# A change to a kernel

A Trainium2 kernel in raw Bass. Each change is traced through the code before it is run; then its result is given, and at the end why.

## The inputs

From the reference program:

~~~python
kernel_name = 'mk_seq_postln_d1_jaxref_r8_88bb48'
~~~

The reference program's inputs, by name, type and shape:

~~~text
L0_attn_X: float32 [8, 256, 256]
L0_attn_ln_g: float32 [256]
L0_attn_ln_b: float32 [256]
L0_attn_Wq: float32 [256, 256]
L0_attn_bq: float32 [256]
L0_attn_Wk: float32 [256, 256]
L0_attn_bk: float32 [256]
L0_attn_Wv: float32 [256, 256]
L0_attn_bv: float32 [256]
L0_attn_Wo: float32 [256, 256]
L0_attn_bo: float32 [256]
L0_ffn_gate_w: float32 [64, 256]
L0_ffn_gate_up_proj: float32 [64, 256, 192]
L0_ffn_down_proj: float32 [64, 96, 256]
L0_ffn_shared_gate_w: float32 [192, 256]
L0_ffn_shared_up_w: float32 [192, 256]
L0_ffn_shared_down_w: float32 [256, 192]
~~~

## The kernel

This version passes the check below. Parts that the changes do not touch are left out, as marked.

~~~python
from contextlib import ExitStack
import numpy as np
import concourse.bass as bass
from concourse import mybir
ALU = mybir.AluOpType
ACT = mybir.ActivationFunctionType
AX = mybir.AxisListType.X
F32 = mybir.dt.float32
BF16 = mybir.dt.bfloat16
U32 = mybir.dt.uint32
P = 128
D = 256
KD = D // P
NB = 8
S = 256
TILES = S // P
NT = NB * TILES
T = NB * S
NH = 16
DH = D // NH
HH = P // DH
E = 64
TOPK = 6
CAP = 64
FI = 96
SI = 2 * FI
NSLOT = E * CAP
NPAIR = E // 2
# ... lines 29 to 32 left out
STACK = 6 * DH
NEGMAX = 3
MASKED = -1e30
# ... lines 36 to 50 stand in the diff
            return ctx.enter_context(nc.sbuf_tensor(name, shape, dt))
        def sem(name):
            return ctx.enter_context(nc.semaphore(name))
        def sems(name, n):
            return [sem(f"{name}{i}") for i in range(n)]
        def dram(name, shape, dt=F32):
# ... lines 57 to 63 stand in the diff
        ones_bf = sb("ones_bf", [P, P], BF16)
        upper = sb("upper", [P, P], BF16)
# ... lines 66 to 72 stand in the diff
        wo = sb("wo", [P, NH // 4, D])
        wgate = sb("wgate", [P, KD, E + 2 * SI])
        wsd = sb("wsd", [FI, 2, D])
        cols = sb("cols", [P, 8])
        bias_row = sb("bias_row", [1, 2, D])
        bias_part = sb("bias_part", [1, 3, 2, D], BF16)
        bias_rest = sb("bias_rest", [1, 2, D])
        bias3 = sb("bias3", [3, 2, D], BF16)
        x_all = sb("x_all", [P, NT, D])
# ... lines 82 to 84 left out
        rstd1 = sb("rstd1", [P, TILES])
        xn = sb("xn", [P, TILES, D])
# ... lines 87 to 94 stand in the diff
        negmax_part = sb("negmax_part", [P, TILES, 3, NH], BF16)
        negmaxT = sb("negmaxT", [3 * NH, S], BF16)
        probs = sb("probs", [P, 2, 3 * 512])
        rowsum = sb("rowsum", [P, S])
        rinv = sb("rinv", [P, S])
        oT = sb("oT", [P, NH // 4, S])
        z = sb("z", [P, TILES, D])
# ... lines 102 to 105 left out
        row = sb("row", [P, 2, TILES, ROW])
# ... lines 107 to 113 left out
        left = sb("left", [P, TILES, E + SENT])
        chosen = sb("chosen", [P, TILES, E], BF16)
# ... lines 116 to 135 stand in the diff
        mv3 = sb("mv3", [P, 2, 2])
        ve3 = sb("ve3", [P, 2])
        rstd3 = sb("rstd3", [P, 4])
# ... lines 139 to 151 stand in the diff
        psG = [ctx.enter_context(nc.psum_tensor(f"psG{i}", [P, 512], F32)) for i in range(2)]
        qk_bank = [psG[1], psO[0]]
        peak_bank = [psM[0], psM[1], psE[0], psE[1]]
# ... lines 155 to 159 left out
        filled = sem("filled")
        x_in = sems("x_in", 3)
        consts = sem("consts")
        pool_step = sem("pool_step")
        setup_v = sem("setup_v")
        route_init = sem("route_init")
# ... lines 166 to 180 left out
        parts_out = sems("parts_out", 2)
        stack_in = sems("stack_in", 2)
# ... lines 183 to 188 left out
        score_ps = sem("score_ps")
        exp_done = sem("exp_done")
        pv_ps = sem("pv_ps")
# ... lines 192 to 211 left out
        sent = sems("sent", 2)
        h_silu = sem("h_silu")
        h_done = sem("h_done")
        hT_ps = sem("hT_ps")
        hT_done = sem("hT_done")
        sd_ps = sem("sd_ps")
# ... lines 218 to 224 stand in the diff
        gu_ps = sem("gu_ps")
        silu_done = sem("silu_done")
# ... lines 227 to 229 left out
        dn_ps = sem("dn_ps")
        eo_low = sem("eo_low")
        eo_high = sem("eo_high")
# ... lines 233 to 239 stand in the diff
        stats3_done = sem("stats3_done")
        mv3_done = sem("mv3_done")
# ... lines 242 to 245 left out
        out_out = sems("out_out", 4)
        def count(b, per, k):
            it, c = b
            v = per * c + k
            return v if it is None else it * (2 * per) + v
        def count_half(b, per, k):
            it, c = b
            v = per * (c // 2) + k
            return v if it is None else it * per + v
        def wait(eng, s, value):
            if isinstance(value, int) and value <= 0:
                return
            eng.wait_ge(s, value)
        def wait_alone(eng, s, value):
            if isinstance(value, int) and value <= 0:
                return
            eng.wait_ge(s, value)
            if not isinstance(value, int):
                eng.nop(nofuse=True)
        def later(b, n):
            return (b[0], b[1] + n)
        def par(b):
            return b[1] % 2
        def tile_of(b, t):
            return count(b, TILES, t)
        def run(eng, step):
            def at(it, i):
                step(*[(it, b) if 0 <= b < NB else None for b in (i + 1, i, i - 1, i - 2)])
            for i in range(-1, 2):
                at(None, i)
            with eng.Fori(0, 2) as it:
                for i in range(2, 4):
# ... lines 278 to 308 stand in the diff
            v = per * c + k
            return v if it is None else it * (WRING * per) + v
        def nth_slot(p, ring, per, k):
            it, c = p
            v = per * (c // ring) + k
            return v if it is None else it * (WRING // ring * per) + v
        block = ctx.enter_context(nc.Block())
        @block.sync
        def _(sp):
            x_rows = io["X"].rearrange("b (t p) d -> p (b t) d", p=P)
            sp.dma_start(x_all[:, 0:TILES], x_rows[:, 0:TILES]).then_inc(x_in[0], 16)
            sp.dma_start(cols[:], io["cols"]).then_inc(small_in, 16)
            sp.dma_start(bias_row[:], io["bias_row"]).then_inc(small_in, 16)
            for w, name, s in ((wq, "Wq", wq_in), (wk, "Wk", wkv_in), (wv, "Wv", wkv_in)):
                sp.dma_start(w[:], io[name].rearrange("(k p) n -> p k n", p=P)).then_inc(s, 16)
            sp.dma_start(x_all[:, TILES:2 * TILES], x_rows[:, TILES:2 * TILES]).then_inc(x_in[1], 16)
            sp.dma_start(wgate[:], io["Wgate"].rearrange("(k p) n -> p k n", p=P)).then_inc(weights_in, 16)
            sp.dma_start(wsd[:], io["Wsd"].rearrange("(k p) n -> p k n", p=FI)).then_inc(weights_in, 16)
            sp.wait_ge(setup_v, 1)
            wo_rows = io["Wo"].rearrange("(g j d) n -> j d g n", j=4, d=DH)
            for j in range(4):
                sp.dma_start(wo[32 * j:32 * j + DH], wo_rows[j]).then_inc(weights_in, 16)
            sp.dma_start(x_all[:, 2 * TILES:], x_rows[:, 2 * TILES:]).then_inc(x_in[2], 16)
            sp.wait_ge(bias_split, 5)
            for c in range(3):
                sp.dma_start(bias3[c:c + 1], bias_part[0:1, c]).then_inc(bias3_in, 16)
            def write_parts(b):
                wait_alone(sp, stack_in[par(b)], count_half(b, 16 * 12, 0))
# ... lines 337 to 342 stand in the diff
                src = parts_d[par(b)].rearrange("m c (d h) t -> m (c d) (h t)", h=HH)
                for m in range(2):
                    heads = slice(HH * m, HH * m + HH)
                    for part, (c0, n) in enumerate(COPIES):
                        sp.dma_start(qs[DH * c0:DH * (c0 + n), par(b), heads, :],
                                     src[m, 0:DH * n]).then_inc(stack_in[par(b)], 16)
                        sp.dma_start(ks[DH * c0:DH * (c0 + n), par(b), heads, :],
                                     src[2 + m, DH * part:DH * (part + 1)].unsqueeze(0).broadcast_to(
                                         (n, DH, HH * S))).then_inc(stack_in[par(b)], 16)
            def negmax_rows(b):
                wait_alone(sp, negmaxT_done, count(b, 1, 1))
                for c in range(3):
                    sp.dma_start(qs[STACK + c:STACK + c + 1, par(b)],
                                 negmaxT[NH * c:NH * (c + 1), :]).then_inc(negmax_in[par(b)], 16)
            def step(f, m, a, r):
                if m:
                    negmax_rows(m)
# ... lines 360 to 371 stand in the diff
                wait_alone(sp, eo_high, nth(p, 1, 1 - GRING))
# ... lines 373 to 399 stand in the diff
            for n in range(NT - 2, NT):
                sp.wait_ge(result_done, n + 1)
                sp.dma_start(out_rows[n], result[:, n % 4]).then_inc(out_out[n % 4], 16)
            for c in range(4):
                sp.wait_ge(out_out[c], 16 * NT // 4)
        @block.gpsimd
        def _(pool):
            g = nc.gpsimd
            def power_in(b):
                wait_alone(pool, mv1_done, count(b, TILES, TILES))
                g.tensor_scalar(ve1[:], mv1[:, :, 1], EPS, None, ALU.add).then_inc(ve1_done, 1)
                wait(pool, ve1_done, count(b, 1, 1))
                g.tensor_tensor(rstd1[:], ve1[:], neg_half[:], ALU.pow).then_inc(rstd1_done, 1)
            g.memset(zeros[:], 0.0).then_inc(pool_step, 1)
            g.memset(ident[:], 0.0).then_inc(pool_step, 1)
            g.memset(before[:], 1.0).then_inc(pool_step, 1)
            g.memset(upper[:], 0.0).then_inc(pool_step, 1)
            g.memset(neg_half[:], -0.5).then_inc(consts, 1)
            g.memset(ones_bf[:], 1.0).then_inc(consts, 1)
            g.memset(lower[:], 0.0).then_inc(pool_step, 1)
            pool.wait_ge(pool_step, 5)
            g.affine_select(ident[:], ident[:], [[-1, P]], ALU.not_equal, 1.0, base=0,
                            channel_multiplier=1).then_inc(consts, 1)
            g.affine_select(before[:], before[:], [[1, P]], ALU.is_gt, 0.0, base=0,
                            channel_multiplier=-1).then_inc(consts, 1)
            g.affine_select(upper[:], upper[:], [[-1, P]], ALU.is_ge, MASKED, base=0,
                            channel_multiplier=1).then_inc(consts, 1)
            g.affine_select(lower[:], lower[:], [[1, P]], ALU.is_ge, MASKED, base=0,
# ... lines 428 to 458 stand in the diff
            def power_mid(b):
                wait_alone(pool, mv2_done, count(b, TILES, TILES))
                g.tensor_scalar(ve2[:], mv2[:, :, 1], EPS, None, ALU.add).then_inc(ve2_done, 1)
                wait(pool, ve2_done, count(b, 1, 1))
                g.tensor_tensor(rstd2[:], ve2[:], neg_half[:], ALU.pow).then_inc(rstd2_done, 1)
# ... lines 464 to 471 stand in the diff
                for j in range(TOPK):
                    g.indirect_dma_start(
                        out=slots_d, out_offset=bass.IndirectOffsetOnAxis(
                            ap=slot_idx[:, par(b), t, j:j + 1], axis=0),
                        in_=row[:, par(b), t, :], in_offset=None, bounds_check=NSLOT - 1,
                        oob_is_err=False).then_inc(sent[par(b)], 16)
            def step(f, m, a, r):
# ... lines 479 to 489 left out
                if f and f[0] is None and f[1] == 2:
# ... lines 491 to 493 left out
            pool.wait_ge(filled, 16 * NB)
            def scatter(p):
                c = p[1] % GRING
# ... lines 497 to 505 stand in the diff
                pool.wait_ge(mv3_done, n + 1)
                g.tensor_scalar(ve3[:, i:i + 1], mv3[:, i, 1:2], EPS, None, ALU.add).then_inc(ve3_done, 1)
# ... lines 508 to 511 left out
        def _(act):
# ... lines 513 to 570 left out
            def step(f, m, a, r):
# ... lines 572 to 592 left out
                    part2(f, 1)
                if a:
# ... lines 595 to 609 stand in the diff
                wait(act, gu_ps, nth(p, 1, -1))
                s.copy(gxT[:, i].rearrange("p k q -> p (k q)"), psG[i][:, 0:D]).then_inc(gT_done, 1)
            def gates(p):
                i = p[1] % 2
                wait(act, gu_ps, nth(p, 1, 1))
                wait(act, hid_done, nth(p, 1, -1))
                s.activation(gate[:, i], psO[i][:, 0:FI], ACT.Silu).then_inc(silu_done, 1)
            def outputs_high(p):
                i, c = p[1] % 2, p[1] % GRING
                wait(act, dn_ps, nth(p, 1, 1))
                wait(act, eo_out[c], nth_slot(p, GRING, 16, 0))
                s.activation(eo[CAP:2 * CAP, c], psE[i][CAP:2 * CAP, 0:D], ACT.Copy,
                             scale=gx[CAP:2 * CAP, c, bass.ds(nth(p, 2, C_PROB + 1), 1)]).then_inc(eo_high, 1)
# ... lines 623 to 640 left out
        def _(dve):
            v = nc.vector
            def x_tiles(b, t=None):
                if t is None:
                    return x_all[:, bass.ds(tile_of(b, 0), TILES)]
                return x_all[:, bass.ds(tile_of(b, t), 1)].rearrange("p o d -> p (o d)")
            def stats_in(b):
                wait(dve, x_in[min(b[1], 2)], 16)
                for t in range(TILES):
                    v.bn_stats(stats1[:, t], x_tiles(b, t)).then_inc(stats1_done, 1)
                wait_alone(dve, stats1_done, count(b, TILES, TILES))
                for t in range(TILES):
                    v.bn_aggr(mv1[:, t], stats1[:, t]).then_inc(mv1_done, 1)
            stats_in((None, 0))
# ... lines 655 to 660 stand in the diff
            rest_row = bias_rest[:]
            v.tensor_copy(bias_part[:, 0], bias_row[:]).then_inc(bias_split, 1)
# ... lines 663 to 666 left out
            dve.wait_ge(bias_split, 3)
# ... lines 668 to 674 stand in the diff
            def norm_in(b):
                wait(dve, rstd1_done, count(b, 1, 1))
                wait(dve, xT_ps, count(b, 1, 0))
                for t in range(TILES):
                    v.tensor_scalar(xn[:, t], x_tiles(b, t), mv1[:, t, 0:1], rstd1[:, t:t + 1],
                                    ALU.subtract, ALU.mult).then_inc(xn_done, 1)
            def rest_of(b, i):
                for m in range(2):
                    mm = 2 * i + m
# ... lines 684 to 687 left out
            def part3(b, i):
                wait(dve, part2_done, count(b, 2, i + 1))
                two = slice(2 * i, 2 * i + 2)
                v.tensor_tensor(parts[:, two, 2], rest[:, two], parts[:, two, 1], ALU.subtract).then_inc(part3_done, 1)
# ... lines 692 to 739 left out
            def route_signals(b, done):
                def chained(ins):
                    done[0] += 1
                    ins.then_inc(route_step, 1)
                    wait_alone(dve, route_step, count(b, ROUTE_STEPS, done[0]))
                def loose(ins):
                    done[0] += 1
                    ins.then_inc(route_step, 1)
                return chained, loose
            def choose(b):
                r = row[:, par(b)]
                chained, loose = route_signals(b, [0])
# ... lines 752 to 763 left out
                chained(v.match_replace(left[:, 1], top8[:, 1], r[:, 1, C_PROB:C_SENT + SENT], -1.0))
                chained(v.tensor_scalar(chosen[:], left[:, :, 0:E], 0.0, None, ALU.is_lt))
                loose(v.tensor_tensor(earlier[:, 1], earlier[:, 0], chosen[:, 0], ALU.add))
            def read_ranks(b):
                _, loose = route_signals(b, [CHOOSE_STEPS])
                wait(dve, rank_ps, count(b, 1, 1))
                rank = psG[1][:, 0:TILES * E].rearrange("p (t e) -> p t e", t=TILES)
# ... lines 771 to 785 stand in the diff
                    if f[0] is not None or f[1] > 0:
# ... lines 787 to 791 left out
                if f and f[0] is None and f[1] == 0:
                    v.memset(ks[STACK:STACK + NEGMAX], 1.0).then_inc(setup_v, 1)
# ... lines 794 to 815 left out
                if f:
# ... lines 817 to 848 stand in the diff
                wait(dve, silu_done, nth(p, 1, 1))
                wait(dve, hidT_ps, nth(p, 1, -1))
                v.tensor_tensor(hid[:, i], psO[i][:, FI:2 * FI], gate[:, i], ALU.mult).then_inc(hid_done, 1)
            def hidden_T(p):
                i = p[1] % 2
                wait(dve, hidT_ps, nth(p, 1, 1))
                wait(dve, dn_ps, nth(p, 1, -1))
                v.tensor_copy(hidT[:, i], psM[i][0:FI, 0:P]).then_inc(hidT_done, 1)
            def outputs_low(p):
                i, c = p[1] % 2, p[1] % GRING
                wait(dve, dn_ps, nth(p, 1, 1))
                wait(dve, eo_out[c], nth_slot(p, GRING, 16, 0))
                v.tensor_scalar(eo[0:CAP, c], psE[i][0:CAP, 0:D],
                                gx[0:CAP, c, bass.ds(nth(p, 2, C_PROB), 1)], None, ALU.mult).then_inc(eo_low, 1)
            destinations((None, 0))
            hidden((None, 0))
            def pair(p):
# ... lines 866 to 870 left out
                if not last:
                    destinations(later(p, 1))
            pair_steps(dve, pair)
            def shift(n):
# ... lines 875 to 877 left out
                v.tensor_scalar(shift3[:, i:i + 1], mv3[:, i, 0:1], rstd3[:, n % 4:n % 4 + 1], -1.0, ALU.mult,
# ... lines 879 to 886 stand in the diff
                v.tensor_tensor(y[:, n % 4], psE[i][:, 0:D], half_sum[:, i], ALU.add).then_inc(y_done, 1)
                dve.wait_ge(y_done, n + 1)
# ... lines 889 to 893 left out
            shift(NT - 1)
# ... lines 895 to 901 stand in the diff
                for k in range(KD):
                    for t in range(TILES):
                        ins = nc.tensor.transpose(psM[0][:, k * S + t * P:k * S + (t + 1) * P],
                                                  xn[:, t, k * P:(k + 1) * P], ident[:])
                ins.then_inc(xT_ps, 1)
            def project(b, i, a, r):
                if i == 0:
# ... lines 909 to 912 left out
                    wait(pe, xnT_done, count(b, KD, KD))
# ... lines 914 to 920 left out
                for m in range(2):
                    for k in range(KD):
                        ins = mm(bank[:, m * S:(m + 1) * S], w[:, k, m * P:(m + 1) * P], xnT[:, k],
                                 start=k == 0, stop=k == KD - 1)
                ins.then_inc(qk_ps, 1)
            def values(b):
                wait(pe, rest_done, count(b, 4, 2))
                for t in range(TILES):
# ... lines 929 to 931 left out
                    ins = mm(psG[1][:, t * D:(t + 1) * D], ones_bf[0:3, :], bias3[:, 0], start=False, stop=True)
# ... lines 933 to 957 left out
            def negmax_T(b, a):
# ... lines 959 to 961 left out
                for t in range(TILES):
                    ins = nc.tensor.transpose(psO[1][0:3 * NH, t * P // 2:(t + 1) * P // 2].bitcast(BF16),
                                              negmax_part[:, t].rearrange("p c h -> p (c h)"), ident_bf[:])
                ins.then_inc(negmaxT_ps, 1)
            def scores(b, u):
                i = par(b)
                grp, j = divmod(u, 3)
                if u == 0:
                    wait(pe, negmax_in[i], count_half(b, 48, 48))
                wait(pe, exp_done, count(b, 12, max(u - 1, 0)))
# ... lines 972 to 978 stand in the diff
                   stop=True, skip_group_check=True).then_inc(score_ps, 1)
            def weighted(b, grp):
                i, bank = par(b), psO[grp % 2]
                if grp == 0:
                    wait(pe, vs_done, count(b, 1, 1))
                    if b[0] is not None or b[1] + 2 <= NB:
# ... lines 985 to 990 left out
                for j in range(4):
                    ins = mm(bank[32 * j:32 * j + 32, P:S], vs[:, i, 1, 4 * grp + j],
# ... lines 993 to 995 left out
            def out_project(b, t):
# ... lines 997 to 1004 left out
                ins = mm(out, ones_bf[0:3, :], bias3[:, 1], start=False, stop=True)
                if t == TILES - 1:
                    ins.then_inc(wo_ps, 1)
            def x1_T(b):
                wait(pe, x1_done, count(b, TILES, TILES))
                for k in range(KD):
                    for t in range(TILES):
                        ins = nc.tensor.transpose(psG[0][:, k * S + t * P:k * S + (t + 1) * P],
                                                  row[:, par(b), t, k * P:(k + 1) * P], ident[:])
                ins.then_inc(x1T_ps, 1)
            def gate_project(b, f, r):
# ... lines 1016 to 1020 left out
                for t in range(TILES):
                    for k in range(KD):
                        ins = mm(psG[1 - t][:, 0:E + 2 * SI], x1T[:, k, t * P:(t + 1) * P], wgate[:, k],
# ... lines 1024 to 1069 left out
                if a:
                    gate_project(a, f, r)
# ... lines 1072 to 1094 stand in the diff
            def rows_T(p):
                i, c = p[1] % 2, p[1] % GRING
                wait(pe, slots_in[c], nth_slot(p, GRING, 16, 16))
                wait(pe, gT_done, nth(p, 1, -1))
                for k in range(KD):
# ... lines 1100 to 1113 stand in the diff
                wait(pe, hid_done, nth(p, 1, 1))
# ... lines 1115 to 1126 stand in the diff
            rows_T((None, 1))
            gate_up((None, 0))
            def pair(p):
                last = p[0] is None and p[1] >= NPAIR - 2
                if not last:
                    rows_T(later(p, 2))
                hidden_T(p)
                if not (last and p[1] == NPAIR - 1):
                    gate_up(later(p, 1))
                down(p)
# ... lines 1137 to 1150 stand in the diff
    from concourse.bass_utils import run_bass_kernel_spmd
    a = {name: np.asarray(x) for name, x in inputs.items()}
    def by_feature(w):
        return w.reshape(-1, 2, HH, DH).transpose(0, 1, 3, 2).reshape(-1, D)
    def halves(x):
        return x.reshape(2, P).T
# ... lines 1157 to 1172 left out
    io = {name: nc.dram_tensor("in_" + name, x.shape, mybir.dt.from_np(x.dtype), kind="ExternalInput").ap()
          for name, x in arrays.items()}
    io["out"] = nc.dram_tensor("out", (NB, S, D), F32, kind="ExternalOutput").ap()
# ... lines 1176 to 1178 left out
~~~

## The check

Each version is built for the chip and then run in the instruction-level simulator with its race detector on. The run must end, and the outputs must be finite and agree with the reference within bounds. A version can fail by a data race, a semaphore race, a deadlock, NaN or inf, wrong values, a read of memory that it has not written, or a refusal by the build. The simulator fills memory that was never written with NaN and refuses most reads of bytes that still belong to an earlier tile. The race detector takes semaphore waits and drains, with what follows from them, as order. Queue order serves between TensorE's matmuls and transposes, except in the row-tile case below; on another engine it does not order a compute instruction's write after an earlier compute instruction's read, whatever the distance. It also counts as data races, when nothing orders them, two engines on one PSUM bank and 32-partition quadrant, reads included; two matmuls from different row tiles of one tiling mode into one bank and quadrant; and two Pool instructions in which different Q7 cores both read or both write the same 16 partitions, the cores being counted from each operand's start partition. A wait on an engine's compute instruction covers its earlier compute instructions. Most reads of SBUF or PSUM bytes last written under another tensor's name are refused, padding included.

## Change 1, to the kernel above

~~~diff
--- before.py
+++ after.py
@@ -36,15 +36,16 @@
 SENT = 2
 C_PROB = D
 C_SENT = C_PROB + E
-C_SLOT = C_SENT + SENT
-C_DEST = C_SLOT + 8
-ROW = C_DEST + 8
+C_TOKEN = C_SENT + SENT
+ROW = C_TOKEN + 1
 AWAY = 65536.0
 CHOOSE_STEPS = 11
 ROUTE_STEPS = 18
 WRING = 8
 GRING = 4
-RRING = 3
+EXTRA = 8
+SUMS = 4
+RRING = 4
 def moe_block_kernel(nc, io):
     with ExitStack() as ctx:
         def sb(name, shape, dt=F32):
@@ -57,7 +58,7 @@
             return nc.dram_tensor(name, shape, dt, kind="Internal").ap()
         parts_d = dram("parts_d", (2, 4, 3, P, S), BF16)
         slots_d = dram("slots_d", (NSLOT, ROW))
-        routed_d = dram("routed_d", (T * TOPK, D))
+        sums_d = dram("sums_d", (SUMS * T, D))
         ident = sb("ident", [P, P])
         ident_bf = sb("ident_bf", [P, P], BF16)
         before = sb("before", [P, P], BF16)
@@ -66,7 +67,7 @@
         lower = sb("lower", [P, P], BF16)
         slot_base = sb("slot_base", [P, TILES, E])
         neg_half = sb("neg_half", [P, TILES])
-        own_slot = sb("own_slot", [P, 1])
+        sum_base = sb("sum_base", [P, 2])
         wq = sb("wq", [P, KD, D])
         wk = sb("wk", [P, KD, D])
         wv = sb("wv", [P, KD, D])
@@ -87,8 +88,8 @@
         xnT = sb("xnT", [P, KD, S])
         parts = sb("parts", [P, 4, 3, S], BF16)
         rest = sb("rest", [P, 4, S])
-        qs = sb("qs", [STACK + NEGMAX, 2, NH, S], BF16)
-        ks = sb("ks", [STACK + NEGMAX, 2, NH, S], BF16)
+        qs = sb("qs", [P, 2, NH, S], BF16)
+        ks = sb("ks", [P, 2, NH, S], BF16)
         vs = sb("vs", [P, 2, TILES, NH, 2 * DH])
         negmax = sb("negmax", [P, TILES, NH])
         negmax_rest = sb("negmax_rest", [P, TILES, NH])
@@ -116,20 +117,17 @@
         earlier = sb("earlier", [P, TILES, E], BF16)
         kept = sb("kept", [P, TILES, E])
         slot = sb("slot", [P, TILES, E])
+        slots_of = sb("slots_of", [P, TILES, 8])
         away = sb("away", [P, TILES, 8])
         slot_idx = sb("slot_idx", [P, 2, TILES, 8], U32)
         hraw = sb("hraw", [P, NT, 2 * SI])
         wgu = sb("wgu", [P, WRING, 2, KD, 2 * FI])
         wdn = sb("wdn", [FI, WRING, 2, D])
         zeros = sb("zeros", [P, 4 * ROW])
-        h_gate = sb("h_gate", [P, 2, SI])
-        h = sb("h", [P, 2, SI])
-        hT = sb("hT", [FI, 2, 2, P])
+        hT = sb("hT", [FI, 2, TILES, 2, P])
         gate = sb("gate", [P, 2, FI])
         hid = sb("hid", [P, 2, FI])
         hidT = sb("hidT", [FI, 2, P])
-        match = sb("match", [P, 8])
-        found = sb("found", [P, 1])
         no_token = sb("no_token", [P, 1])
         dest_idx = sb("dest_idx", [P, GRING], U32)
         stats3 = sb("stats3", [P, 2, 6])
@@ -139,13 +137,27 @@
         shift3 = sb("shift3", [P, 2])
         attend_flat = probs[:].rearrange("p a b -> p (a b)")
         gx = attend_flat[:, 0:GRING * ROW].rearrange("p (c r) -> p c r", c=GRING)
+        h_flat = attend_flat[:, GRING * ROW:GRING * ROW + 4 * TILES * SI].rearrange(
+            "p (w i t n) -> p w i t n", w=2, i=2, t=TILES)
+        h_gate, h = h_flat[:, 0], h_flat[:, 1]
         eo = oT[:]
         gxT = z[:].rearrange("p i (k q) -> p i k q", k=KD)
         half_sum = xn[:]
         result = rest[:]
         weights_flat = wgu[:].rearrange("p n e k i -> p (n e k i)")
-        routed = weights_flat[:, 0:RRING * TOPK * D].rearrange("p (c j d) -> p c j d", c=RRING, j=TOPK)
-        y = weights_flat[:, RRING * TOPK * D:(RRING * TOPK + 4) * D].rearrange("p (c d) -> p c d", c=4)
+        sums = weights_flat[:, 0:RRING * SUMS * D].rearrange("p (c j d) -> p c j d", c=RRING, j=SUMS)
+        y = weights_flat[:, RRING * SUMS * D:(RRING * SUMS + 4) * D].rearrange("p (c d) -> p c d", c=4)
+        places = []
+        for n, flat in ((10, qs[:].rearrange("p a h t -> p (a h t)").bitcast(F32)),
+                        (4, parts[:].rearrange("p m c t -> p (m c t)").bitcast(F32)),
+                        (2, vs[:].rearrange("p a b h d -> p (a b h d)"))):
+            width = KD * 2 * FI
+            places += [flat[:, i * width:(i + 1) * width].rearrange("p (k i) -> p k i", k=KD) for i in range(n)]
+        wdn_extra = ks[:].rearrange("p a h t -> p (a h t)").bitcast(F32).rearrange("p (n e d) -> p n e d", e=2, d=D)
+        def gate_up_of(c, e):
+            return places[2 * c + e] if c < EXTRA else wgu[:, c % WRING, e]
+        def down_of(c):
+            return wdn_extra[0:FI, c] if c < EXTRA else wdn[:, c % WRING]
         psM = [ctx.enter_context(nc.psum_tensor(f"psM{i}", [P, 512], F32)) for i in range(2)]
         psE = [ctx.enter_context(nc.psum_tensor(f"psE{i}", [P, 512], F32)) for i in range(2)]
         psO = [ctx.enter_context(nc.psum_tensor(f"psO{i}", [P, 512], F32)) for i in range(2)]
@@ -218,7 +230,7 @@
         sh_done = sem("sh_done")
         dest_cols = sem("dest_cols")
         slots_in = sems("slots_in", GRING)
-        wexp_first = sem("wexp_first")
+        wexp_first = sems("wexp_first", EXTRA)
         wexp_in = sems("wexp_in", WRING)
         gT_ps = sem("gT_ps")
         gT_done = sem("gT_done")
@@ -233,7 +245,7 @@
         dest_step = sem("dest_step")
         dest_done = sem("dest_done")
         eo_out = sems("eo_out", GRING)
-        routed_in = sems("routed_in", RRING)
+        sums_in = sems("sums_in", RRING)
         half_ps = sem("half_ps")
         half_done = sem("half_done")
         y_done = sem("y_done")
@@ -278,31 +290,25 @@
                     at(it, i)
             for i in range(NB - 2, NB + 2):
                 at(None, i)
-        def tile_steps(eng, first, second):
-            def ahead(b, t):
-                first(*((b, 1) if t == 0 else (later(b, 1), 0)))
-                second(b, t)
-            first((None, 0), 0)
+        def seq_steps(eng, first, second):
+            first((None, 0))
             for c in range(2):
-                for t in range(TILES):
-                    ahead((None, c), t)
+                first((None, c + 1))
+                second((None, c))
             with eng.Fori(0, NB // 2 - 2) as it:
                 for c in (2, 3):
-                    for t in range(TILES):
-                        ahead((it, c), t)
-            for c in range(NB - 2, NB):
-                for t in range(TILES):
-                    if (c, t) == (NB - 1, TILES - 1):
-                        second((None, c), t)
-                    else:
-                        ahead((None, c), t)
+                    first((it, c + 1))
+                    second((it, c))
+            first((None, NB - 1))
+            second((None, NB - 2))
+            second((None, NB - 1))
         def pair_steps(eng, step):
-            for c in range(WRING):
+            for c in range(WRING + GRING):
                 step((None, c))
             with eng.Fori(0, NPAIR // WRING - 2) as it:
-                for c in range(WRING, 2 * WRING):
+                for c in range(WRING + GRING, 2 * WRING + GRING):
                     step((it, c))
-            for c in range(NPAIR - WRING, NPAIR):
+            for c in range(NPAIR - GRING, NPAIR):
                 step((None, c))
         def nth(p, per, k):
             it, c = p
@@ -337,6 +343,14 @@
                 wait_alone(sp, part3_done, count(b, 2, 2))
                 sp.dma_start(parts_d[par(b)].rearrange("m c p t -> p (m c) t"),
                              parts[:].rearrange("p m c t -> p (m c) t")).then_inc(parts_out[par(b)], 16)
+            gu_rows = io["gate_up"].rearrange("(n e) (k p) i -> n p e k i", e=2, p=P)
+            dn_rows = io["down"].rearrange("(n e) i d -> n i e d", e=2)
+            def load_weights(p, signal):
+                n, c = nth(p, 1, 0), p[1]
+                for e in range(2):
+                    sp.dma_start(gate_up_of(c, e), gu_rows[bass.ds(n, 1), :, e].rearrange(
+                        "o p k i -> p (o k) i")).then_inc(signal, 16)
+                sp.dma_start(down_of(c), dn_rows[bass.ds(n, 1)].rearrange("o i e d -> i (o e) d")).then_inc(signal, 16)
             def stack(b):
                 wait_alone(sp, parts_out[par(b)], count_half(b, 16, 16))
                 wait_alone(sp, score_ps, count(b, 12, -12))
@@ -360,12 +374,19 @@
                 if f:
                     write_parts(f)
                     stack(f)
+                if f and f[0] is None and f[1] == NB - 1:
+                    for c in range(EXTRA, EXTRA + WRING):
+                        load_weights((None, c), wexp_in[c % WRING])
             run(sp, step)
+            sp.wait_ge(score_ps, 12 * NB)
+            sp.wait_ge(pv_ps, 4 * NB)
+            for i in range(2):
+                sp.wait_ge(parts_out[i], 16 * NB // 2)
+            for c in range(EXTRA):
+                load_weights((None, c), wexp_first[c])
             for i in range(2):
                 sp.wait_ge(sent[i], 16 * CLEARS + 16 * 6 * TILES * NB // 2)
             slot_rows = slots_d.rearrange("(n p) r -> p n r", p=P)
-            gu_rows = io["gate_up"].rearrange("(n e) (k p) i -> n p e k i", e=2, p=P)
-            dn_rows = io["down"].rearrange("(n e) i d -> n i e d", e=2)
             def load_pair(p):
                 c = p[1] % GRING
                 wait_alone(sp, eo_low, nth(p, 1, 1 - GRING))
@@ -373,27 +394,21 @@
                 wait_alone(sp, dest_done, nth(p, 1, 1 - GRING))
                 sp.dma_start(gx[:, c], slot_rows[:, bass.ds(nth(p, 1, 0), 1)].rearrange(
                     "p o r -> p (o r)")).then_inc(slots_in[c], 16)
-            def load_weights(p):
-                c, n = p[1] % WRING, nth(p, 1, 0)
-                wait_alone(sp, dn_ps, nth(p, 1, 1 - WRING))
-                for e in range(2):
-                    sp.dma_start(wgu[:, c, e], gu_rows[bass.ds(n, 1), :, e].rearrange(
-                        "o p k i -> p (o k) i")).then_inc(wexp_in[c], 16)
-                sp.dma_start(wdn[:, c], dn_rows[bass.ds(n, 1)].rearrange("o i e d -> i (o e) d")).then_inc(
-                    wexp_in[c], 16)
             def load(p):
-                if p[1] >= WRING:
-                    load_weights(p)
                 load_pair(p)
+                if WRING + GRING <= p[1] < NPAIR - GRING:
+                    ahead = later(p, GRING)
+                    wait_alone(sp, dn_ps, nth(p, 1, 1 - GRING))
+                    load_weights(ahead, wexp_in[ahead[1] % WRING])
             pair_steps(sp, load)
             for c in range(GRING):
                 sp.wait_ge(eo_out[c], 16 * NPAIR // GRING)
-            routed_rows = routed_d.rearrange("(n p j) d -> n p j d", p=P, j=TOPK)
+            sum_rows = sums_d.rearrange("(j n p) d -> n p j d", j=SUMS, p=P)
             out_rows = io["out"].rearrange("b (t p) d -> (b t) p d", p=P)
             for n in range(NT):
                 c = n % RRING
-                wait_alone(sp, y_done, n - RRING + 1)
-                sp.dma_start(routed[:, c], routed_rows[n]).then_inc(routed_in[c], 16)
+                wait(sp, y_done, n - RRING + 1)
+                sp.dma_start(sums[:, c], sum_rows[n]).then_inc(sums_in[c], 16)
                 if n >= 2:
                     sp.wait_ge(result_done, n - 1)
                     sp.dma_start(out_rows[n - 2], result[:, (n - 2) % 4]).then_inc(out_out[(n - 2) % 4], 16)
@@ -428,31 +443,19 @@
                             channel_multiplier=-1).then_inc(consts, 1)
             g.iota(slot_base[:], [[0, TILES], [CAP, E]], base=1, channel_multiplier=0,
                    allow_small_or_imprecise_dtypes=True).then_inc(consts, 1)
-            g.iota(own_slot[:], [[0, 1]], base=1 - P, channel_multiplier=1,
-                   allow_small_or_imprecise_dtypes=True).then_inc(consts, 1)
             for i in range(2):
-                g.iota(row[:, i, :, C_DEST:C_DEST + 8], [[TOPK * P, TILES], [1, 8]],
-                       base=1 + (i - 2) * TOPK * S, channel_multiplier=TOPK,
+                g.iota(row[:, i, :, C_TOKEN], [[P, TILES]], base=1 + (i - 2) * S, channel_multiplier=1,
                        allow_small_or_imprecise_dtypes=True).then_inc(consts, 1)
             power_in((None, 0))
             slots_flat = slots_d.rearrange("(p n) r -> p (n r)", p=P)
-            routed_flat = routed_d.rearrange("(p n) d -> p (n d)", p=P)
-            routed_piece = T * TOPK // P * D // NB
+            sums_flat = sums_d.rearrange("(p n) d -> p (n d)", p=P)
+            piece = SUMS * T // P * D // NB
             blank = 4 * D
-            gu_rows = io["gate_up"].rearrange("(n e) (k p) i -> n p e k i", e=2, p=P)
-            dn_rows = io["down"].rearrange("(n e) i d -> n i e d", e=2)
             def background(b):
-                it, c = b
-                n = count(b, 1, 0)
-                for e in range(2):
-                    pool.dma_start(wgu[:, bass.ds(n, 1), e].rearrange("p o k i -> p (o k) i"),
-                                   gu_rows[bass.ds(n, 1), :, e].rearrange("o p k i -> p (o k) i")
-                                   ).then_inc(wexp_first, 16)
-                pool.dma_start(wdn[:, bass.ds(n, 1)].rearrange("p o e d -> p (o e) d"),
-                               dn_rows[bass.ds(n, 1)].rearrange("o i e d -> i (o e) d")).then_inc(wexp_first, 16)
-                pool.dma_start(routed_flat[:, bass.ds(n * routed_piece, routed_piece)].rearrange(
-                    "p (n w) -> p n w", w=blank), zeros[:, 0:blank].unsqueeze(1).broadcast_to(
-                        (P, routed_piece // blank, blank))).then_inc(filled, 16)
+                wait_alone(pool, stack_in[par(b)], count_half(b, 16 * 12, 16 * 12))
+                pool.dma_start(sums_flat[:, bass.ds(count(b, piece, 0), piece)].rearrange("p (n w) -> p n w", w=blank),
+                               zeros[:, 0:blank].unsqueeze(1).broadcast_to((P, piece // blank, blank))
+                               ).then_inc(filled, 16)
             def clear_slots(i):
                 for n in range(CLEARS * i, CLEARS * (i + 1)):
                     pool.dma_start(slots_flat[:, n * 4 * ROW:(n + 1) * 4 * ROW], zeros[:]).then_inc(sent[n % 2], 16)
@@ -464,8 +467,8 @@
             def dispatch(b, t):
                 if t == 0:
                     wait_alone(pool, sent[par(b)], count_half(b, 16 * 6 * TILES, 16 * CLEARS))
-                    dest = row[:, par(b), :, C_DEST:C_DEST + 8]
-                    g.tensor_scalar(dest, dest, float(2 * TOPK * S), None, ALU.add).then_inc(dest_cols, 1)
+                    token = row[:, par(b), :, C_TOKEN]
+                    g.tensor_scalar(token, token, float(2 * S), None, ALU.add).then_inc(dest_cols, 1)
                     wait_alone(pool, dest_cols, count(b, 1, 1))
                     wait_alone(pool, x1_done, count(b, TILES, TILES))
                     wait_alone(pool, route_step, count(b, ROUTE_STEPS, ROUTE_STEPS))
@@ -497,9 +500,12 @@
                 wait_alone(pool, eo_low, nth(p, 1, 1))
                 wait_alone(pool, eo_high, nth(p, 1, 1))
                 wait_alone(pool, dest_done, nth(p, 1, 1))
-                g.indirect_dma_start(out=routed_d, out_offset=bass.IndirectOffsetOnAxis(
+                if p[1] >= 2:
+                    q = later(p, -2)
+                    wait_alone(pool, eo_out[q[1] % GRING], nth_slot(q, GRING, 16, 16))
+                g.indirect_dma_start(out=sums_d, out_offset=bass.IndirectOffsetOnAxis(
                     ap=dest_idx[:, c:c + 1], axis=0), in_=eo[:, c], in_offset=None,
-                    bounds_check=T * TOPK - 1, oob_is_err=False).then_inc(eo_out[c], 16)
+                    bounds_check=SUMS * T - 1, oob_is_err=False, compute_op=ALU.add).then_inc(eo_out[c], 16)
             pair_steps(pool, scatter)
             for n in range(NT):
                 i = n % 2
@@ -595,15 +601,15 @@
                     gate_out(a)
             run(act, step)
             act.wait_ge(hraw_done, NT)
-            def shared(b, t):
-                wait(act, h_done, count(b, TILES, t - 1))
-                s.activation(h_gate[:, t], hraw[:, bass.ds(tile_of(b, t), 1), 0:SI].rearrange("p o n -> p (o n)"),
+            def shared(b):
+                wait(act, h_done, count(b, 1, -1))
+                s.activation(h_gate[:, par(b)], hraw[:, bass.ds(tile_of(b, 0), TILES), 0:SI],
                              ACT.Silu).then_inc(h_silu, 1)
-            def shared_T(b, t):
-                wait(act, hT_ps, count(b, TILES, t + 1))
-                wait(act, sd_ps, count(b, TILES, t - 1))
-                s.copy(hT[:, t].rearrange("p c q -> p (c q)"), psM[t][0:FI, 0:2 * P]).then_inc(hT_done, 1)
-            tile_steps(act, shared, shared_T)
+            def shared_T(b):
+                wait(act, hT_ps, count(b, 1, 1))
+                wait(act, sd_ps, count(b, 1, -1))
+                s.copy(hT[:, par(b)].rearrange("p t c q -> p (t c q)"), psM[par(b)][0:FI, :]).then_inc(hT_done, 1)
+            seq_steps(act, shared, shared_T)
             def rows_T(p):
                 i = p[1] % 2
                 wait(act, gT_ps, nth(p, 1, 1))
@@ -655,6 +661,10 @@
             v.memset(wo[:], 0.0).then_inc(setup_v, 1)
             v.memset(vs[:], 1.0).then_inc(setup_v, 1)
             v.memset(earlier[:], 0.0).then_inc(route_init, 1)
+            for i in range(2):
+                for e in range(2):
+                    v.memset(sum_base[CAP * e:CAP * (e + 1), i:i + 1], float((2 * i + e) * T - 1)).then_inc(
+                        route_init, 1)
             v.memset(row[:, :, :, C_SENT:C_SENT + SENT], 2.0).then_inc(rank_read, 1)
             dve.wait_ge(small_in, 32)
             v.tensor_scalar(cols[:, 4:6], cols[:, 4:6], Q_SCALE, None, ALU.mult).then_inc(setup_v, 1)
@@ -668,7 +678,7 @@
             v.tensor_tensor(rest_row, rest_row, bias_part[:, 1], ALU.subtract).then_inc(bias_split, 1)
             dve.wait_ge(bias_split, 4)
             v.tensor_copy(bias_part[:, 2], rest_row).then_inc(bias_split, 1)
-            dve.wait_ge(consts, 10)
+            dve.wait_ge(consts, 9)
             v.tensor_copy(ident_bf[:], ident[:]).then_inc(setup_v, 1)
             dve.wait_ge(wq_in, 16)
             v.tensor_scalar(wq[:], wq[:], Q_SCALE, None, ALU.mult).then_inc(setup_v, 1)
@@ -771,15 +781,14 @@
                 loose(v.scalar_tensor_tensor(kept[:], rank, float(CAP), chosen[:], ALU.is_lt, ALU.mult))
                 v.tensor_tensor(slot[:], rank, slot_base[:], ALU.add).then_inc(rank_read, 1)
             def place(b):
-                r = row[:, par(b)]
                 chained, loose = route_signals(b, [CHOOSE_STEPS + 1])
                 wait_alone(dve, rank_read, count(b, 1, 2))
                 loose(v.tensor_tensor(earlier[:, 0], earlier[:, 1], chosen[:, 1], ALU.add))
                 chained(v.tensor_tensor(slot[:], slot[:], kept[:], ALU.mult))
-                loose(v.max(r[:, 0, C_SLOT:C_SLOT + 8], slot[:, 0]))
-                chained(v.max(r[:, 1, C_SLOT:C_SLOT + 8], slot[:, 1]))
-                chained(v.tensor_scalar(away[:], r[:, :, C_SLOT:C_SLOT + 8], 0.0, AWAY, ALU.is_equal, ALU.mult))
-                loose(v.scalar_tensor_tensor(slot_idx[:, par(b)], r[:, :, C_SLOT:C_SLOT + 8], -1.0, away[:],
+                loose(v.max(slots_of[:, 0], slot[:, 0]))
+                chained(v.max(slots_of[:, 1], slot[:, 1]))
+                chained(v.tensor_scalar(away[:], slots_of[:], 0.0, AWAY, ALU.is_equal, ALU.mult))
+                loose(v.scalar_tensor_tensor(slot_idx[:, par(b)], slots_of[:], -1.0, away[:],
                                              ALU.add, ALU.add))
             def step(f, m, a, r):
                 if f:
@@ -817,32 +826,29 @@
                     rest_of(f, 1)
                     part3(f, 0)
                     part3(f, 1)
-            dve.wait_ge(route_init, 1)
+            dve.wait_ge(route_init, 5)
             dve.wait_ge(rank_read, 1)
             run(dve, step)
             dve.wait_ge(x1_kept, NB)
-            def shared(b, t):
-                wait(dve, h_silu, count(b, TILES, t + 1))
-                wait(dve, hT_ps, count(b, TILES, t - 1))
-                v.tensor_tensor(h[:, t], h_gate[:, t],
-                                hraw[:, bass.ds(tile_of(b, t), 1), SI:2 * SI].rearrange("p o n -> p (o n)"),
+            def shared(b):
+                wait(dve, h_silu, count(b, 1, 1))
+                wait(dve, hT_ps, count(b, 1, -1))
+                v.tensor_tensor(h[:, par(b)], h_gate[:, par(b)], hraw[:, bass.ds(tile_of(b, 0), TILES), SI:2 * SI],
                                 ALU.mult).then_inc(h_done, 1)
-            def shared_out(b, t):
-                wait(dve, sd_ps, count(b, TILES, t + 1))
-                v.tensor_tensor(x_tiles(b, t), psE[t][:, 0:D], x_tiles(b, t), ALU.add).then_inc(sh_done, 1)
-            tile_steps(dve, shared, shared_out)
+            def shared_out(b):
+                wait(dve, sd_ps, count(b, 1, 1))
+                v.tensor_tensor(x_tiles(b), psE[par(b)][:].rearrange("p (t d) -> p t d", t=TILES), x_tiles(b),
+                                ALU.add).then_inc(sh_done, 1)
+            seq_steps(dve, shared, shared_out)
             def destinations(p):
                 c = p[1] % GRING
                 wait_alone(dve, slots_in[c], nth_slot(p, GRING, 16, 16))
-                v.tensor_scalar(own_slot[:], own_slot[:], float(P), None, ALU.add).then_inc(dest_step, 1)
-                wait_alone(dve, dest_step, nth(p, 3, 1))
-                v.scalar_tensor_tensor(match[:], gx[:, c, C_SLOT:C_SLOT + 8], own_slot[:], gx[:, c, C_DEST:C_DEST + 8],
-                                       ALU.is_equal, ALU.mult, accum_out=found[:]).then_inc(dest_step, 1)
-                wait_alone(dve, dest_step, nth(p, 3, 2))
-                v.tensor_scalar(no_token[:], found[:], 0.0, AWAY, ALU.is_equal, ALU.mult).then_inc(dest_step, 1)
-                wait_alone(dve, dest_step, nth(p, 3, 3))
+                v.tensor_scalar(no_token[:], gx[:, c, C_TOKEN:C_TOKEN + 1], 0.0, AWAY, ALU.is_equal,
+                                ALU.mult).then_inc(dest_step, 1)
+                wait_alone(dve, dest_step, nth(p, 1, 1))
                 wait_alone(dve, eo_out[c], nth_slot(p, GRING, 16, 0))
-                v.scalar_tensor_tensor(dest_idx[:, c:c + 1], found[:], -1.0, no_token[:], ALU.add,
+                v.scalar_tensor_tensor(dest_idx[:, c:c + 1], gx[:, c, C_TOKEN:C_TOKEN + 1],
+                                       sum_base[:, p[1] % 2:p[1] % 2 + 1], no_token[:], ALU.add,
                                        ALU.add).then_inc(dest_done, 1)
             def hidden(p):
                 i = p[1] % 2
@@ -879,8 +885,8 @@
                                 ALU.mult).then_inc(shift3_done, 1)
             for n in range(NT):
                 i, c = n % 2, n % RRING
-                dve.wait_ge(routed_in[c], 16 * (n // RRING + 1))
-                v.reduce_sum(half_sum[:, i], routed[:, c, 3:].rearrange("p j d -> p d j"), AX).then_inc(half_done, 1)
+                dve.wait_ge(sums_in[c], 16 * (n // RRING + 1))
+                v.tensor_tensor(half_sum[:, i], sums[:, c, 2], sums[:, c, 3], ALU.add).then_inc(half_done, 1)
                 dve.wait_ge(half_done, n + 1)
                 dve.wait_ge(half_ps, n + 1)
                 wait(dve, result_done, n - 3)
@@ -895,7 +901,7 @@
         @block.tensor
         def _(pe):
             mm = nc.tensor.matmul
-            pe.wait_ge(consts, 10)
+            pe.wait_ge(consts, 9)
             def transpose_in(b):
                 wait(pe, xn_done, count(b, TILES, TILES))
                 wait(pe, peak_read, count(b, 12, -12))
@@ -972,7 +978,7 @@
                 for n in range(2 if j < 2 else 4):
                     h_, width, q0 = (4 * grp + 2 * j + n, S, 0) if j < 2 else (4 * grp + n, P, P)
                     keys = slice(0, P) if j < 2 else slice(P, S)
-                    mm(psE[u % 2][:, n * width:(n + 1) * width], ks[:, i, h_, keys], qs[:, i, h_, q0:S],
+                    mm(psE[u % 2][:, n * width:(n + 1) * width], ks[0:STACK + NEGMAX, i, h_, keys], qs[0:STACK + NEGMAX, i, h_, q0:S],
                        start=n == 0, stop=False, skip_group_check=True)
                 out = psE[u % 2][:].rearrange("p (h q) -> p h q", h=2 if j < 2 else 4)[:, :, 0:P]
                 mm(out, ident_bf[:], lower[:].unsqueeze(1).broadcast_to((P, 2 if j < 2 else 4, P)), start=False,
@@ -1072,23 +1078,25 @@
             run(pe, step)
             pe.wait_ge(peak_read, 12 * NB)
             pe.wait_ge(exp_done, 12 * NB)
-            def shared_T(b, t):
-                wait(pe, h_done, count(b, TILES, t + 1))
-                wait(pe, hT_done, count(b, TILES, t - 1))
-                for c in range(2):
-                    ins = nc.tensor.transpose(psM[t][0:FI, c * P:(c + 1) * P], h[:, t, c * FI:(c + 1) * FI],
-                                              ident[:])
+            def shared_T(b):
+                wait(pe, h_done, count(b, 1, 1))
+                wait(pe, hT_done, count(b, 1, -1))
+                for t in range(TILES):
+                    for c in range(2):
+                        ins = nc.tensor.transpose(psM[par(b)][0:FI, (2 * t + c) * P:(2 * t + c + 1) * P],
+                                                  h[:, par(b), t, c * FI:(c + 1) * FI], ident[:])
                 ins.then_inc(hT_ps, 1)
-            def shared_down(b, t):
-                wait(pe, hT_done, count(b, TILES, t + 1))
-                wait(pe, sh_done, count(b, TILES, t - 1))
-                for c in range(2):
-                    ins = mm(psE[t][:, 0:D], hT[:, t, c], wsd[:, c], start=c == 0, stop=c == 1)
+            def shared_down(b):
+                wait(pe, hT_done, count(b, 1, 1))
+                wait(pe, sh_done, count(b, 1, -1))
+                for t in range(TILES):
+                    for c in range(2):
+                        ins = mm(psE[par(b)][:, t * D:(t + 1) * D], hT[:, par(b), t, c], wsd[:, c], start=c == 0,
+                                 stop=c == 1)
                 ins.then_inc(sd_ps, 1)
-            tile_steps(pe, shared_T, shared_down)
-            pe.wait_ge(wexp_first, 48 * WRING)
-            pe.wait_ge(hT_done, NT)
-            pe.wait_ge(sh_done, NT)
+            seq_steps(pe, shared_T, shared_down)
+            pe.wait_ge(hT_done, NB)
+            pe.wait_ge(sh_done, NB)
             pe.wait_ge(route_step, ROUTE_STEPS * NB)
             pe.wait_ge(hraw_done, NT)
             pe.wait_ge(oT_done, 4 * NB)
@@ -1100,14 +1108,17 @@
                     ins = nc.tensor.transpose(psG[i][:, k * P:(k + 1) * P], gx[:, c, k * P:(k + 1) * P], ident[:])
                 ins.then_inc(gT_ps, 1)
             def gate_up(p):
-                i, c = p[1] % 2, p[1] % WRING
-                wait(pe, wexp_in[c], nth_slot(p, WRING, 48, 0))
+                i, c = p[1] % 2, p[1]
+                if c < EXTRA:
+                    pe.wait_ge(wexp_first[c], 48)
+                else:
+                    wait(pe, wexp_in[c % WRING], nth_slot(p, WRING, 48, 0))
                 wait(pe, gT_done, nth(p, 1, 1))
                 wait(pe, hid_done, nth(p, 1, -1))
                 for k in range(KD):
                     for e in range(2):
                         ins = mm(psO[i][CAP * e:CAP * (e + 1), 0:2 * FI], gxT[:, i, k, CAP * e:CAP * (e + 1)],
-                                 wgu[:, c, e, k], start=k == 0, stop=k == KD - 1)
+                                 gate_up_of(c, e)[:, k], start=k == 0, stop=k == KD - 1)
                 ins.then_inc(gu_ps, 1)
             def hidden_T(p):
                 i = p[1] % 2
@@ -1115,12 +1126,12 @@
                 wait(pe, hidT_done, nth(p, 1, -1))
                 nc.tensor.transpose(psM[i][0:FI, 0:P], hid[:, i], ident[:]).then_inc(hidT_ps, 1)
             def down(p):
-                i, c = p[1] % 2, p[1] % WRING
+                i, c = p[1] % 2, p[1]
                 wait(pe, hidT_done, nth(p, 1, 1))
                 wait(pe, eo_low, nth(p, 1, -1))
                 wait(pe, eo_high, nth(p, 1, -1))
                 for e in range(2):
-                    ins = mm(psE[i][CAP * e:CAP * (e + 1), 0:D], hidT[:, i, CAP * e:CAP * (e + 1)], wdn[:, c, e],
+                    ins = mm(psE[i][CAP * e:CAP * (e + 1), 0:D], hidT[:, i, CAP * e:CAP * (e + 1)], down_of(c)[:, e],
                              start=True, stop=True)
                 ins.then_inc(dn_ps, 1)
             rows_T((None, 0))
@@ -1137,14 +1148,14 @@
             pair_steps(pe, pair)
             for n in range(NT):
                 i, c = n % 2, n % RRING
-                pe.wait_ge(routed_in[c], 16 * (n // RRING + 1))
+                pe.wait_ge(sums_in[c], 16 * (n // RRING + 1))
                 wait(pe, y_done, n - 1)
                 if n < 2:
                     pe.wait_ge(eo_low, NPAIR)
                     pe.wait_ge(eo_high, NPAIR)
                 mm(psE[i][:, 0:D], ident[:], x_all[:, n], start=True, stop=False)
-                for j in range(3):
-                    ins = mm(psE[i][:, 0:D], ident[:], routed[:, c, j], start=False, stop=j == 2)
+                for j in range(2):
+                    ins = mm(psE[i][:, 0:D], ident[:], sums[:, c, j], start=False, stop=j == 1)
                 ins.then_inc(half_ps, 1)
 def kernel(**inputs):
     import concourse.bacc as bacc
~~~

### Trace

1. Hunks in order.
- Constants: `C_TOKEN` replaces `C_SLOT`/`C_DEST`, `ROW` becomes 323; `EXTRA`=8, `SUMS`=4, `RRING`=4.
- Buffers: `sums_d` for `routed_d`; `sum_base`, `slots_of` added; `qs`, `ks` widened to 128 partitions; `hT` doubled; `h_gate`, `h` become views of `probs`; `places` and `wdn_extra` are views of `qs`, `parts`, `vs`, `ks`.
- Semaphores: `wexp_first` becomes eight, `sums_in` four.
- Loops: `seq_steps` replaces `tile_steps`; `pair_steps` is re-split.
- SP: weight loads move here. Pool: token iota, fill of `sums_d`, accumulating scatter.
- ACT, DVE, PE: shared expert per sequence, shorter `destinations`, four sums at the end; `consts` target 9, `route_init` target 5.

2. Space and view sizes. `qs` holds 2*16*256 bf16 = 4096 fp32; ten places of 384 take 3840. `parts` holds 1536 fp32, exactly four places. `vs` holds 2048, two places take 768. That is 16 places for 8 pairs. `ks` gives 4096 = 8*2*256. `probs` has 3072: `gx` takes 4*323 = 1292 and `h_flat` 1536, ending at 2828. `wgu` has 6144: `sums` takes 4096 and `y` ends at 5120. SBUF shrinks: `h_gate` and `h` free 3072 bytes, `hT` adds 2048. Views keep the parent tensor's name, so reads find bytes under the right name.

3. Constants count. neg_half, ones_bf, ident, before, upper, lower, slot_base make 7, and two token iotas make 9. The waits say 9. `route_init` receives 1 + 4 = 5, as waited.

4. Token values. The iota gives 1 + (i-2)*256 + 128t + p; the add of 512 at dispatch gives token+1 for sequence i on its first use, and 512 more on each later use. The add is behind `sent[par(b)]`, so the scatters of b-2 have read the row. Correct.

5. `pair_steps` by hand: c=0..11, then two trips of 12..19 (n = 12..19, 20..27), then 28..31. All 32 pairs occur once.

6. Weight loads. Pairs 8..15 go to `wgu[c % 8]` at f=7 and raise each `wexp_in` to 48. In the loop, p=12 with it=0 loads pair 16 into slot 0 after `dn_ps` reaches 9, so pair 8 has been consumed. The last trip n=27 loads 31 after `dn_ps` 24, which covers pair 23 in slot 7. `gate_up` at c=8 waits for 48*1; at c=16 for 96; at (1,20), n=28, for 96+48 = 144, its third load of slot 4. Pairs below 8 wait for `wexp_first[c]` 48, from three DMAs. Each view choice depends on c, and c < 8 only outside the loop.

7. Are `qs`, `ks`, `vs`, `parts` free when pairs 0..7 land? SP waits for `score_ps` 96, `pv_ps` 32 and 64 on each `parts_out`. `scores` is the last printed reader of `qs`/`ks`, `weighted` of `vs`. For `parts`, the outgoing DMA follows `part3_done`, which covers DVE's earlier reads. The increment lines of `pv_ps` are left out; four groups per sequence match `oT_done` 4*NB. The score matmul keeps 99 rows by its slices.

8. `h_gate` on top of `probs`: could ACT overwrite probabilities that PE still reads? ACT first passes `act.wait_ge(hraw_done, NT)`. The last `hraw` needs the last gate projection, which needs `x1_done`, which follows the attention of that sequence. DVE's `h` write follows `h_silu`. `gx` DMAs follow all `sent`, which need `x1_done` too.

9. `seq_steps`: first 0; first 1, second 0; first 2, second 1; loop trips first 3..6 and second 2..5; then first 7, second 6, second 7. Semaphore values at b=2: ACT waits `h_done` 1, so h_gate[0] has been read; DVE waits `h_silu` 3 and `hT_ps` 1; PE waits `hT_done` 1 for psM[0], and `sh_done` 1 for psE[0]. Each is met by b=0's work, already issued, so no cycle appears. The banks alternate by parity, so PE and the readers are kept apart by these waits.

10. PSUM flags. Two groups share psE[par(b)], columns 0:256 and 256:512. The second `start` clears bits of the bank, but the first group is complete by then; the Trainium skill's PSUM page says that only bits, not data, are cleared. Four transposes of 128 fill 512 columns.

11. `place`: the two maxes write `slots_of`; the chained second max is waited for before `away`. The next sequence's max comes after chained waits that cover the old `slot_idx` read. Eighteen steps remain.

12. `destinations` loses the `own_slot` step, whose wait used to cover the previous `found` reader. Does anything now order the `no_token` write of p+1 after the `dest_idx` read of p? `slots_in` does not. But `hidden_T(p)` is issued after `destinations(p)`, raises `hidT_done`, PE's `down(p)` waits on it, and `outputs_low(p)` waits `dn_ps` p+1. The wait on `hidT_done` covers DVE's earlier instructions, `dest_idx(p)` included. The body of `pair` is left out, but it ends with `destinations(later(p, 1))`, so both calls come earlier. Ordered.

13. Index arithmetic. token+1 + (2i+e)*2048 - 1 is row j*T + token with j = 2i+e, at most 8191. An empty slot reads 0 and gets at least 65535, past `bounds_check`. All are exact in fp32.

14. Accumulation. The DMA page of the Trainium skill warns that a repeated destination in one DMA, or two accumulates in flight on the same bytes, loses additions. Within one DMA the halves go to different j, and a token holds one slot per expert. Pairs p and p+1 differ in i. Pair p waits for p-2: c=12 waits `eo_out[2]` at 16*2+16 = 48, third use of that slot (2, 6, 10); it=1 adds 32. Pair p-2 itself waited for p-4, so the chain holds. The issuer is Pool, which is what accumulation needs.

15. Zeros first: piece = 2048, eight pieces cover 16384 per partition, and Pool waits `filled` 128. The new wait in `background` asks `stack_in` for 192 per sequence of that parity, twelve DMAs of 16, which matches `write_parts`. Could it block Pool ahead of a result that the stack needs? The Pool step's order is in lines left out, so this stays open; nothing printed shows a cycle.

16. Tail. Row (j n p) matches token n*128+p. SP refills `sums[c]` at n after `y_done` n-3, so tile n-4 was read by DVE and, through `half_ps`, by PE. x_all + sums 0 and 1 on PE plus sums 2 and 3 on DVE is the full sum.

17. No fault was found in the printed lines. The riskiest new access is the accumulating scatter into `sums_d`, closed by the `eo_out[q[1] % GRING]` wait together with `sum_base`'s parity split; `no_token` comes next and is closed through `hidT_done` and `dn_ps`. The remaining doubt is `background`'s wait inside an unseen step order. The forecast is a pass.

Verdict before the run: it passes the check (chance of passing: 77 in 100).

### Result

The version passed the check.

## Why change 1 passed

A near version failed with a data race:

~~~text
RaceCondition: Serialization hazard (Pool instruction with Q7 core 4 writing SBUF partitions 64-79 then Pool instruction with Q7 core 0 writing SBUF partitions 64-79): the earlier instruction is Pool instruction #17 and engine Pool is only synchronized with Pool instructions through #11 when the current instruction issues; two Q7 cores both reading, or both writing, the same 16 SBUF partitions at the same time can corrupt data and hang the Pool engine (seen on trn2 hardware). Make the Pool engine wait for the earlier instruction's completion before it issues the current one.
Earlier instruction:
[cut]
~~~

From that version to this one:

~~~diff
--- before.py
+++ after.py
@@ -445,9 +445,7 @@
                    allow_small_or_imprecise_dtypes=True).then_inc(consts, 1)
             for i in range(2):
-                for e in range(2):
-                    g.memset(sum_base[CAP * e:CAP * (e + 1), i:i + 1], float((2 * i + e) * T - 1)).then_inc(consts, 1)
-            for i in range(2):
                 g.iota(row[:, i, :, C_TOKEN], [[P, TILES]], base=1 + (i - 2) * S, channel_multiplier=1,
                        allow_small_or_imprecise_dtypes=True).then_inc(consts, 1)
+            power_in((None, 0))
             slots_flat = slots_d.rearrange("(p n) r -> p (n r)", p=P)
             sums_flat = sums_d.rearrange("(p n) d -> p (n d)", p=P)
@@ -664,4 +662,8 @@
             v.memset(vs[:], 1.0).then_inc(setup_v, 1)
             v.memset(earlier[:], 0.0).then_inc(route_init, 1)
+            for i in range(2):
+                for e in range(2):
+                    v.memset(sum_base[CAP * e:CAP * (e + 1), i:i + 1], float((2 * i + e) * T - 1)).then_inc(
+                        route_init, 1)
             v.memset(row[:, :, :, C_SENT:C_SENT + SENT], 2.0).then_inc(rank_read, 1)
             dve.wait_ge(small_in, 32)
@@ -677,5 +679,5 @@
             dve.wait_ge(bias_split, 4)
             v.tensor_copy(bias_part[:, 2], rest_row).then_inc(bias_split, 1)
-            dve.wait_ge(consts, 13)
+            dve.wait_ge(consts, 9)
             v.tensor_copy(ident_bf[:], ident[:]).then_inc(setup_v, 1)
             dve.wait_ge(wq_in, 16)
@@ -825,5 +827,5 @@
                     part3(f, 0)
                     part3(f, 1)
-            dve.wait_ge(route_init, 1)
+            dve.wait_ge(route_init, 5)
             dve.wait_ge(rank_read, 1)
             run(dve, step)
@@ -900,5 +902,5 @@
         def _(pe):
             mm = nc.tensor.matmul
-            pe.wait_ge(consts, 13)
+            pe.wait_ge(consts, 9)
             def transpose_in(b):
                 wait(pe, xn_done, count(b, TILES, TILES))
~~~

The easiest place to break was the fill of `sum_base`, whose halves start at partitions 0 and `CAP` = 64. In the near version Pool did it: `g.memset(sum_base[CAP * e:CAP * (e + 1), i:i + 1], ...)`. Pool counts its Q7 cores from the operand's start partition, so for the e = 1 memset core 0 writes partitions 64-79. In a full-height Pool write core 4 writes them.

The message names exactly that: "Q7 core 4 writing SBUF partitions 64-79 then ... Q7 core 0", with Pool synchronized only through #11 while the earlier one is #17. The pair is likely an iota just before, such as `slot_base`, and the first memset at partition 64; the instruction text is cut. The deciding rule comes from the message and the check's statement on cores; the GPSIMD page adds that consecutive Pool instructions are no barrier between cores.

In the passing version the four memsets are `v.memset` on VectorE, which has no Q7 cores, and the printed Pool setup works on all 128 partitions from 0. The counts follow: `consts` 13 - 4 = 9, `route_init` 1 + 4 = 5. `dve.wait_ge(route_init, 5)` precedes `destinations`, the only reader of `sum_base`. The other risk, accumulating scatters on the same rows, is held by the `eo_out` wait two pairs back.

On a chip. No chip run of this version is shown, and a pass in the simulator leaves that open.

The trace in hindsight. The forecast was right. Step 3 confirmed 9 and 5 and step 14 closed the scatter order, but no step asked why VectorE fills `sum_base` in halves, so the Q7 hazard that the near version met went unexamined.

Step 9 is false in "Each is met by b=0's work": `h_silu` 3 is met by ACT's own Silu for b=2, which waits only for `h_done` 1, so its finding of no cycle stands.

Step 15's "which matches `write_parts`" holds for the count in that function's wait, `count_half(b, 16 * 12, 0)`; the twelve `stack_in` DMAs themselves are in `stack`, 2 * (3 + 3) if `COPIES`, left out, has three parts.

Step 2's "SBUF shrinks" is true, but its sum is partial: `zeros` and `row` also lose 240 bytes per partition each, `slots_of` adds 64, and `ks` and `qs` add no bytes per partition.

Steps 7, 12 and 15 rested partly on left-out lines; the pass settles step 15's open doubt about a block in the simulator.

To carry over. When a change fills part of a tile from a start partition other than 0, check which engine does it: on Pool the cores are counted from that start, so a wait or an explicit drain is needed against earlier Pool writes of the same 16 partitions by another core.
